# A change to a kernel

A Trainium2 kernel in raw Bass. Each change is traced through the code before it is run; then its result is given, and at the end why.

## The inputs

The reference program's inputs, by name, type and shape:

~~~text
x: float32 [16, 128, 128]
cond_1024: float32 [16, 128]
L0_cond_Wx: float32 [128, 512]
L0_cond_Wh: float32 [128, 512]
L0_cond_b: float32 [512]
L0_attn_W_theta: float32 [32, 128]
L0_attn_W_phi: float32 [32, 128]
L0_attn_W_g: float32 [128, 128]
L0_cond2_Wx: float32 [128, 512]
L0_cond2_Wh: float32 [128, 512]
L0_cond2_b: float32 [512]
L0_ffn_W1: float32 [128, 512]
L0_ffn_b1: float32 [512]
L0_ffn_W2: float32 [512, 128]
L0_ffn_b2: float32 [128]
~~~

## The kernel

This version passes the check below. Parts that the changes do not touch are left out, as marked.

~~~python
import math
from contextlib import ExitStack
import concourse.bass as bass
from concourse import mybir
def build(nc, x, cond, l1_wx, l1_wh, l1_b, w_theta, w_phi, w_g,
          l2_wx, l2_wh, l2_b, f_w1, f_b1, f_w2, f_b2, out):
    f32 = mybir.dt.float32
    bf16 = mybir.dt.bfloat16
    f16 = mybir.dt.float16
    ALU = mybir.AluOpType
    ACT = mybir.ActivationFunctionType
    NB, T, D = x.shape
    H = D
    LAT = w_theta.shape[0]
    P = 128
    CH = P // NB
    NCH = T // CH
    ITER = NCH // 2
# ... lines 19 to 25 stand in the diff
    SC_OUT = 1.0 / math.sqrt(D)
    Z_UNIT = 2.0 ** 10
    W_LOW, W_HIGH = 2.0 ** 8, 2.0 ** 18
    i32 = mybir.dt.int32
    EXPONENT = 0x7F800000
    ctx = ExitStack()
    with ctx:
        def sb(name, shape, dt=f32):
            return ctx.enter_context(nc.sbuf_tensor(name, shape, dt))
        def ps(name):
            return ctx.enter_context(nc.psum_tensor(name, [P, 512], f32))
        def sem(name):
            return ctx.enter_context(nc.semaphore(name))
        x_rows = sb("x_rows", [P, 2, D])
        xT = sb("xT", [P, NCH + 1, P])
        x2T = sb("x2T", [P, NCH + 1, P])
        xin = sb("xin", [P, 2, P])
        xres = sb("xres", [P, 2, P])
        ident = sb("ident", [P, P])
        ones = sb("ones", [P, P])
        wx = [sb(f"wx{n}", [P, 4 * H]) for n in (1, 2)]
        wh = [sb(f"wh{n}", [P, 4 * H]) for n in (1, 2)]
        bias = [sb(f"bias{n}", [P, 4 * H]) for n in (1, 2)]
# ... lines 49 to 54 left out
        w_pow = sb("w_pow", [P, 1])
        w_inv = sb("w_inv", [P, 1])
        units = sb("units", [P, 2])
        exponent = sb("exponent", [P, 1], i32)
# ... lines 59 to 64 stand in the diff
        wtp = sb("wtp", [P, 2, D])
        wg_rows = sb("wg_rows", [P, D])
        proj = sb("proj", [P, 2, D])
        w1 = sb("w1", [P, NJ * P])
        w2 = sb("w2", [P, NJ, D])
        b1 = sb("b1", [P, NJ])
        b2 = sb("b2", [P, D])
        fgate = sb("fgate", [P, NB])
        ogate = sb("ogate", [P, NB])
        scan = sb("scan", [P, 98])
        h_hi = sb("h_hi", [P, STEPS, NB], f16)
        h_lo = sb("h_lo", [P, STEPS, NB], f16)
        warm = sb("warm", [P, 1])
        warm_w = sb("warm_w", [P, P], bf16)
        warm_x = sb("warm_x", [P, 512], bf16)
        zeros = sb("zeros", [P, 2 * P], bf16)
        ring = sb("ring", [P, STEPS, NB])
        hist = sb("hist", [P, 2, P])
        hist_late = sb("hist_late", [P, NB, T - STEPS])
        rows = sb("rows", [P, 2, 2 * D])
        rows_t = sb("rows_t", [P, NB, 2 * D])
        rows0 = sb("rows0", [P, D])
        proj_at = sb("proj_at", [P, D])
        queries = sb("queries", [P, 2 * P])
        batch_of = sb("batch_of", [NB, P])
        same_batch = sb("same_batch", [P, 2 * P])
        scores = sb("scores", [P, 2 * P])
        p_batch = sb("p_batch", [P, NB, D])
# ... lines 93 to 99 stand in the diff
        c_psum = c_scan.rearrange("p (b k) -> p b k", k=3)[:, :, 2]
        scan_mul, scan_add = scan[:, 0:3 * NB], scan[:, 3 * NB + 1:6 * NB + 1]
        gi_slots = scan[:, 2:6 * NB + 2].rearrange("p (g b k) -> p g b k", g=2, k=3)[:, :, :, 0]
        fc_slots = scan_add.rearrange("p (b k) -> p b k", k=3)[:, :, 2]
        ident_ready = sem("ident_ready")
        weights2_loaded = sem("weights2_loaded")
        cond_loaded = sem("cond_loaded")
        rows_loaded = [sem("rows_loaded0"), sem("rows_loaded1")]
        x_transposed = sem("x_transposed")
# ... lines 109 to 114 left out
        consts_ready = sem("consts_ready")
# ... lines 116 to 125 left out
        rows_kept = sem("rows_kept")
        f_ready = [sem("f_ready1"), sem("f_ready2")]
        gi_ready = [sem("gi_ready1"), sem("gi_ready2")]
        o_ready = [sem("o_ready1"), sem("o_ready2")]
        f_done = [sem("f_done1"), sem("f_done2")]
# ... lines 131 to 137 left out
        o_done = [sem("o_done1"), sem("o_done2")]
        c_ready = [sem("c_ready1"), sem("c_ready2")]
        h_ready = [sem("h_ready1"), sem("h_ready2")]
        hi_ready = [sem("hi_ready1"), sem("hi_ready2")]
# ... lines 142 to 147 stand in the diff
        outer_ready = sem("outer_ready")
        p_kept = sem("p_kept")
        late_attn_ready = sem("late_attn_ready")
        batch_ready = sem("batch_ready")
# ... lines 152 to 154 left out
        scores_kept = sem("scores_kept")
        rows0_ready = sem("rows0_ready")
        rows0_kept = sem("rows0_kept")
        early_attn_ready = sem("early_attn_ready")
        x2_first = sem("x2_first")
        x2_done = sem("x2_done")
        xin_loaded = [sem("xin_loaded0"), sem("xin_loaded1")]
        xres_loaded = [sem("xres_loaded0"), sem("xres_loaded1")]
        x2_projected = sem("x2_projected")
# ... lines 164 to 167 left out
        y_copied = sem("y_copied")
        y_stored = [sem("y_stored0"), sem("y_stored1")]
        block = ctx.enter_context(nc.Block())
        def gate_cols(g):
            return slice(g * H, (g + 1) * H)
        x_ctb = x.rearrange("b (c t) d -> c t b d", t=CH)
        out_tb = out.rearrange("b (c t) d -> c t b d", t=CH)
# ... lines 175 to 182 left out
        def part(layer, which, g):
            return wh_parts[layer][:, which, gate_cols(g)]
        def rest_of_first(g):
            nc.vector.scalar_tensor_tensor(out=part(0, 1, g), in0=wh[0][:, gate_cols(g)], scalar=w_unit(0),
                                           in1=part(0, 0, g), op0=ALU.mult, op1=ALU.subtract
                                           ).then_inc(parts_ready[0], 1)
        PARTS = [2 + 3, 3 + 2]
# ... lines 190 to 194 left out
        def _(sp):
# ... lines 196 to 198 left out
            sp.dma_start(bias[0][0:1, :], l1_b.unsqueeze(0)).then_inc(bias1_loaded, 16)
# ... lines 200 to 202 left out
            def move_rows(c, slot):
                sp.wait_ge(rows_kept, c + 3 + (c == NCH - 1))
                sp.dma_start(rows_t[c * CH:(c + 1) * CH, :, :], rows[:, slot, :]).then_inc(rows_moved[slot], 16)
            for c in range(NCH):
                if c < NCH - 1:
                    sp.wait_ge(x_transposed, c + 1)
                    sp.dma_start(x_rows[:, c % 2, :], x_ctb[min(c + 2, NCH - 1)]).then_inc(rows_loaded[c % 2], 16)
                if c >= 1:
                    move_rows(c - 1, c % 2)
            move_rows(NCH - 1, 0)
# ... lines 213 to 217 left out
            sp.wait_ge(x2_done, NB // 2)
            def bring(i, half):
                c = i * 2 + half
                sp.wait_ge(y_ready, c)
                sp.dma_start(xres[:, half:half + 1, :], x2T[:, bass.ds(c, 1), :]).then_inc(xres_loaded[half], 16)
                sp.wait_ge(x2_projected, c)
                sp.dma_start(xin[:, 1 - half:2 - half, :], x2T[:, bass.ds(c + 1, 1), :]
                             ).then_inc(xin_loaded[1 - half], 16)
            def store(c, slot, count):
                sp.wait_ge(y_copied, count + 1)
                sp.dma_start(out_tb[c], y_sb[:, slot, :]).then_inc(y_stored[slot], 16)
            sp.dma_start(xres[:, 1, :], x2T[:, 1, :]).then_inc(xres_loaded[1], 16)
            store(0, 0, 2)
            with sp.Fori(1, ITER) as i:
                bring(i, 0)
                c1 = sp.snap(i * 2 - 1)
                sp.wait_ge(y_copied, c1 + 3)
                sp.dma_start(out_tb[bass.ds(c1, 1)].rearrange("o t b d -> (o t) b d"), y_sb[:, 1, :]
# ... lines 236 to 238 left out
                sp.wait_ge(y_copied, c2 + 3)
                sp.dma_start(out_tb[bass.ds(c2, 1)].rearrange("o t b d -> (o t) b d"), y_sb[:, 0, :]
                             ).then_inc(y_stored[0], 16)
            store(NCH - 1, 1, NCH + 1)
            for slot in range(2):
                sp.wait_ge(y_stored[slot], 16 * (NCH // 2 + 1 + slot))
        @block.gpsimd
        def _(pool):
# ... lines 247 to 255 left out
            nc.gpsimd.memset(bias[1][:], 0.0).then_inc(bias2_cleared, 1)
            pool.wait_ge(bias2_cleared, 1)
            pool.dma_start(bias[1][0:1, :], l2_b.unsqueeze(0)).then_inc(weights2_loaded, 16)
            pool.dma_start(wx[1][:], l2_wx).then_inc(weights2_loaded, 16)
            pool.dma_start(wh[1][:], l2_wh).then_inc(wh2_loaded, 16)
            pool.dma_start(w1[:], f_w1).then_inc(weights2_loaded, 16)
            pool.dma_start(w2[:], f_w2.rearrange("(j p) d -> p j d", p=P)).then_inc(weights2_loaded, 16)
            pool.dma_start(b1[:], f_b1.rearrange("(j p) -> p j", p=P),
                           allow_slow_non_contiguous=True).then_inc(weights2_loaded, 16)
# ... lines 265 to 291 stand in the diff
            def keep_warm(bank, n):
                for _ in range(n):
                    nc.tensor.matmul(bank[:, :], warm_w[:], warm_x[:], start=True, stop=True)
# ... lines 295 to 308 stand in the diff
                        for part in range(2):
                            last = nc.tensor.matmul(step_out(p, t, g), wh_parts[layer][:, part, gate_cols(g)],
                                                    h[:, (s - 1) % STEPS, :],
                                                    start=False, stop=True, skip_group_check=True)
                    return last
                pe.wait_ge(h_ready[layer], count)
                nc.tensor.matmul(step_out(p, t, GF), whf[layer][:], ring[:, (s - 1) % STEPS, :],
                                 start=False, stop=True, skip_group_check=True).then_inc(f_ready[layer], 1)
                pe.wait_ge(hi_ready[layer], count)
# ... lines 318 to 329 stand in the diff
            pe.wait_ge(consts_ready, 1)
            keep_warm(bankV, 6)
            pe.wait_ge(ident_ready, 2)
            pe.wait_ge(rows_loaded[0], 16)
            nc.tensor.transpose(bankU[:, 0:P], x_rows[:, 0, :], ident[:]).then_inc(x_transposed, 1)
            pe.wait_ge(cond_loaded, 16)
            nc.tensor.transpose(bankY[:, 0:NB], cond_rows[:], ident[0:NB, 0:NB]).then_inc(cond_transposed, 1)
            pe.wait_ge(bias_ready, 1)
            bias_gate(0, 0, GG)
            pe.wait_ge(wh1_loaded, 16)
            pe.wait_ge(h0_kept, 1)
            bias_gate(0, 0, GI)
            initial(0, GI)
            top_product(0, gibank[1][:, 0:P])
            pe.wait_ge(wh_ready, 1)
            initial(0, GG)
            pe.wait_ge(xT_kept, 1)
            pe.wait_ge(wx1_loaded, 16)
# ... lines 348 to 360 stand in the diff
            nc.tensor.matmul(bankY[:, 2 * P:3 * P], wtp[:, 0, :], wtp[:, 1, :], start=True, stop=True)
            nc.tensor.transpose(bankY[:, P:2 * P], wg_rows[:], ident[:])
            pe.wait_ge(batch_ready, 1)
            nc.tensor.matmul(bankY[:, 3 * P:4 * P], batch_of[:], batch_of[:], start=True, stop=True
                             ).then_inc(proj_ready, 1)
            pe.wait_ge(ring_cleared, 2)
            def row_products(half, bank):
                nc.tensor.matmul(bank[:, 0:2 * D], ring[:, CH * half:CH * half + CH, :].rearrange("p t b -> p (t b)"),
                                 proj[:].rearrange("p a n -> p (a n)"), start=True, stop=True).then_inc(rows_ready, 1)
            def score_products(c0, keys, q0, n):
                return nc.tensor.matmul(bankY[:, 2 * P + c0:2 * P + c0 + n], keys, queries[:, q0:q0 + n],
                                        start=True, stop=True)
# ... lines 373 to 378 stand in the diff
                    pe.wait_ge(rows_loaded[1 - p], i * 16 + 16 * (p + 1))
                    nc.tensor.transpose(bankU[:, 0:P], x_rows[:, 1 - p, :], ident[:]).then_inc(x_transposed, 1)
                if s == 2 and first:
                    pe.wait_ge(rows_kept, 1)
                    pe.sem_inc(rows_ready, 1)
                if t == 0 and not (first and s == 0):
# ... lines 385 to 392 stand in the diff
                                     ).then_inc(queries_ready, 1)
                if t == 4:
                    pe.wait_ge(queries_kept, i * 2 + (p + 1))
# ... lines 396 to 450 stand in the diff
                if q >= 1:
                    pe.wait_ge(p_kept, q)
                for k in range(2):
                    last = nc.tensor.matmul(bankU[:, P * k:P * k + P],
                                            rows_t[:, 2 * q + k, 0:D], rows_t[:, 2 * q + k, D:2 * D],
                                            start=True, stop=True)
                last.then_inc(outer_ready, 1)
# ... lines 458 to 481 stand in the diff
                                        ring[:, CH * half:CH * half + CH, :].rearrange("p t b -> p (t b)"),
                                        start=True, stop=True)
            def ffn_down(j):
                return nc.tensor.matmul(bankY[:, 0:D], relu[:, j, :], w2[:, j, :], start=False, stop=(j == NJ - 1))
# ... lines 486 to 512 stand in the diff
                    for j in (2 * s - 20, 2 * s - 19):
# ... lines 514 to 524 stand in the diff
                    ffn_down(0)
                    ffn_down(1)
                if s == 15:
# ... lines 528 to 546 stand in the diff
                        for j in range(2, 4):
                            last = ffn_up(1 - p, j)
                        last.then_inc(hidden_ready, 1)
                    if t == 2:
                        pe.wait_ge(xres_loaded[1 - p], i * 16 + 16)
                        pe.wait_ge(y_copied, c + 1)
# ... lines 553 to 557 left out
                    if t == 5:
                        pe.wait_ge(relu_done, c * 4 + 4)
                        ffn_down(2)
# ... lines 561 to 573 stand in the diff
            pe.wait_ge(hi_ready[1], T)
            for j in range(NJ):
                ffn_up(1, j, UP_BANKS[j]).then_inc(hidden_ready, 1)
            for j in range(NJ):
                if j % 2 == 0:
                    pe.wait_ge(relu_done, 4 * NCH + 1 + j // 2)
                else:
                    pe.wait_ge(relu_act_done, 1 + j // 2)
                last = ffn_down(j)
            last.then_inc(y_ready, 1)
        @block.scalar
        def _(act):
# ... lines 586 to 590 left out
            nc.scalar.mul(xT[:, 0, :], bankU[:, 0:P], Z_UNIT).then_inc(xT_kept, 1)
            act.wait_ge(cond_transposed, 1)
            nc.scalar.mul(h0[:], bankY[:, 0:NB], Z_UNIT).then_inc(h0_kept, 1)
            def high_parts(layer):
                nc.scalar.mul(wh_parts[layer][:, 0, :], wh[layer][:], w_unit(layer)).then_inc(parts_ready[layer], 1)
            def keep_proj(k):
                if k == 0:
                    act.wait_ge(proj_ready, 1)
                    act.wait_ge(scale_made[0], SCALED)
                    nc.scalar.mul(proj[:, 0, :], bankY[:, 0:P], pair_back(0))
                    nc.scalar.mul(proj[:, 1, :], bankY[:, P:2 * P], h_back(0))
                else:
                    nc.scalar.mul(proj_at[:], bankY[:, 2 * P:3 * P], pair_back(0)).then_inc(rows_kept, 1)
            def set_layer2(s):
                if s == 4:
                    act.wait_ge(weights2_loaded, 96)
                    nc.scalar.mul(wx[1][:, 0:3 * H], wx[1][:, 0:3 * H], Z_UNIT).then_inc(set2_ready, 1)
                if s == 5:
                    nc.scalar.mul(wx[1][:, gate_cols(GG)], wx[1][:, gate_cols(GG)], 2.0 * Z_UNIT).then_inc(set2_ready, 1)
                    nc.scalar.mul(bias[1][:, gate_cols(GG)], bias[1][:, gate_cols(GG)], 2.0).then_inc(set2_ready, 1)
                if s == 6:
                    act.wait_ge(scale_made[1], 2)
                    nc.scalar.mul(wh[1][:, gate_cols(GG)], wh[1][:, gate_cols(GG)], 2.0).then_inc(set2_ready, 1)
# ... lines 614 to 619 left out
                if s == 14:
                    nc.scalar.mul(whf[1][:], wh[1][:, gate_cols(GF)], w_unit(1)).then_inc(parts_ready[1], 1)
                if s == 15:
                    nc.scalar.mul(w1[:], w1[:], h_back(1)).then_inc(set2_ready, 1)
            def step(layer, s, n, first=False, opening=False):
                p, t = s // CH, s % CH
                n1 = n + 1
                if opening:
# ... lines 628 to 634 stand in the diff
                    act.wait_ge(scale_made[0], SCALED - 2)
                    high_parts(0)
                act.wait_ge(gi_ready[layer], n1)
                nc.scalar.activation(gi_slots,
# ... lines 639 to 645 stand in the diff
                                     scale=0.5).then_inc(h_inputs[layer], 1)
            def keep_rows(slot, i, c, bank=bankY):
# ... lines 648 to 655 stand in the diff
                    nc.scalar.mul(xT[:, bass.ds(c, 1), :].rearrange("p c n -> p (c n)"),
                                  bankU[:, 0:P], Z_UNIT).then_inc(xT_kept, 1)
                if t == 2 and s == 2 and first:
                    act.wait_ge(rows_cleared, 1)
                    nc.scalar.copy(same_batch[:].rearrange("p (c n) -> p c n", c=2),
                                   bankY[:, 3 * P:4 * P].unsqueeze(1).broadcast_to([P, 2, P])).then_inc(rows_kept, 1)
                elif t == 2:
                    keep_rows(p, i, i * 2 + p)
                if t == 3:
                    act.wait_ge(queries_ready, i * 2 + (p + 1))
                    nc.scalar.copy(queries[:], bankU[:, 0:2 * P]).then_inc(queries_kept, 1)
            for s in range(STEPS):
                step(0, s, s, first=s == 0, opening=s == 0)
                beside1(0, s, first=True)
# ... lines 670 to 689 stand in the diff
                    nc.scalar.copy(p_batch[:, 2 * q:2 * q + 2, :].rearrange("p a n -> p (a n)"),
                                   bankU[:, 0:2 * D]).then_inc(p_kept, 1)
# ... lines 692 to 697 stand in the diff
                                     bias=b1[:, j:j + 1]).then_inc(relu_act_done, 1)
        @block.vector
        def _(dve):
            nc.vector.memset(warm_w[:], 1.0)
            nc.vector.memset(warm_x[:], 1.0).then_inc(consts_ready, 1)
            nc.vector.memset(bias[0][:], 0.0).then_inc(bias1_cleared, 1)
            nc.vector.memset(ones[:], Z_UNIT)
            nc.vector.memset(zeros[:], 0.0).then_inc(consts_ready, 1)
            nc.vector.memset(ring[:, CH:STEPS, :], 0.0).then_inc(ring_cleared, 1)
# ... lines 707 to 711 left out
            nc.vector.tensor_copy(batch_of[:].rearrange("p (t b) -> p t b", b=NB),
                                  ident[0:NB, 0:NB].unsqueeze(1).broadcast_to([NB, CH, NB])).then_inc(batch_ready, 1)
# ... lines 714 to 746 left out
            def fills_of(layer, made):
                dve.wait_ge(scale_made[layer], made)
                nc.vector.tensor_scalar(unit_fill[layer][:], ones[:, 0:NB], h_unit(layer), 1.0 / Z_UNIT,
# ... lines 750 to 754 left out
            nc.vector.tensor_scalar(bias[0][:, gate_cols(GG)], bias[0][:, gate_cols(GG)], 2.0, None,
# ... lines 756 to 758 left out
            nc.vector.tensor_scalar(wh[0][:, gate_cols(GG)], wh[0][:, gate_cols(GG)], 2.0, None,
                                    ALU.mult).then_inc(wh_ready, 1)
            dve.wait_ge(wx1_loaded, 16)
            nc.vector.tensor_scalar(wx[0][:, gate_cols(GG)], wx[0][:, gate_cols(GG)], 2.0, None,
                                    ALU.mult).then_inc(wx_ready, 1)
            top_of(0, gibank[1][:, 0:P])
# ... lines 765 to 768 left out
            nc.vector.tensor_scalar(whf[0][:], wh[0][:, gate_cols(GF)], w_unit(0), None,
# ... lines 770 to 772 left out
            rest_of_first(GG)
            def step(layer, s, n, first=False, opening=False):
                n1 = n + 1
                if not opening:
                    dve.wait_ge(f_done[layer], n1)
                    nc.vector.tensor_tensor(out=fc_slots, in0=fgate[:], in1=c_psum,
                                            op=ALU.mult).then_inc(scan_inputs[layer], 1)
                dve.wait_ge(scan_inputs[layer], n * 2 + 2)
                nc.vector.tensor_tensor_scan(out=c_scan, data0=scan_mul, data1=scan_add, initial=0.0,
                                             op0=ALU.mult, op1=ALU.add).then_inc(c_ready[layer], 1)
                if first:
                    rest_of_first(GI)
                dve.wait_ge(o_done[layer], n1)
                nc.vector.tensor_tensor(out=ogate_h[:], in0=ogate[:], in1=unit_fill[layer][:],
                                        op=ALU.mult).then_inc(h_inputs[layer], 1)
                dve.wait_ge(h_inputs[layer], n * 2 + 2)
                nc.vector.tensor_tensor(out=ring[:, s, :], in0=tanhc, in1=ogate_h[:],
                                        op=ALU.mult).then_inc(h_ready[layer], 1)
                nc.vector.tensor_tensor(out=h_hi[:, s, :], in0=tanhc, in1=ogate_h[:],
                                        op=ALU.mult).then_inc(hi_ready[layer], 1)
                dve.wait_ge(hi_ready[layer], n1)
                nc.vector.tensor_tensor(out=h_lo[:, s, :], in0=ring[:, s, :], in1=h_hi[:, s, :],
                                        op=ALU.subtract).then_inc(lo_ready[layer], 1)
                if first:
                    rest_of_first(GO)
            def keep_scores(n):
                nc.vector.tensor_tensor(out=scores[:, 0:n], in0=bankY[:, 2 * P:2 * P + n], in1=same_batch[:, 0:n],
                                        op=ALU.mult).then_inc(scores_kept, 1)
            def early_x2(c):
                dve.wait_ge(early_attn_ready, c + 1)
                nc.vector.scalar_tensor_tensor(out=x2T[:, c, :], in0=xT[:, c, :], scalar=1.0 / Z_UNIT,
                                               in1=bankV[:, P * c:P * c + P], op0=ALU.mult, op1=ALU.add
                                               ).then_inc(x2_first, 1)
            def beside1(i, s):
                p, t = s // CH, s % CH
                if t == 5:
                    dve.wait_ge(scores_ready, i * 2 + (p + 1))
                    keep_scores(2 * P)
                if t == CH - 1:
                    kept = ring[:, CH * p:CH * p + CH, :]
                    if isinstance(i, int):
                        out = hist[:, p, :].rearrange("p (t b) -> p t b", b=NB)
                    else:
                        out = hist_late[:, :, bass.ds(i * STEPS + (p * CH - STEPS), CH)].rearrange("p b t -> p t b")
                    nc.vector.tensor_copy(out, kept).then_inc(hist_done, 1)
# ... lines 818 to 821 left out
            for s in range(STEPS):
                step(0, s, s, first=s == 0, opening=s == 0)
                beside1(0, s)
# ... lines 825 to 833 left out
                if s == 4:
                    top_of(1, bankU[:, 2 * P:3 * P])
# ... lines 836 to 847 left out
            with dve.Fori(1, ITER) as i:
                for s in range(STEPS):
                    step(0, s, i * STEPS + s)
                    beside1(i, s)
            dve.wait_ge(scores_ready, NCH + 1)
            keep_scores(P)
            dve.wait_ge(lo_ready[0], T)
            nc.vector.memset(fc_slots, 0.0).then_inc(scan_inputs[1], 1)
            early_x2(0)
            dve.wait_ge(scale_made[1], SCALED + 2)
            def late_x2(q):
# ... lines 859 to 865 stand in the diff
                return tile[:, 2:NCH, :].rearrange("p c (t b) -> p b c t", b=NB)
            dve.sem_inc(y_copied, 2)
            dve.sem_inc(relu_done, 4)
            def relu_block(j, bank=bankU):
                nc.vector.tensor_scalar(relu[:, j, :], bank[:, P * j:P * j + P],
                                        b1[:, j:j + 1], 0.0, ALU.add, ALU.max).then_inc(relu_done, 1)
            for s in range(STEPS):
                step(1, s, s, opening=s == 0)
                if s == 0:
                    dve.wait_ge(scores_ready, NCH + 2)
# ... lines 876 to 887 left out
                if s == 15:
                    dve.wait_ge(y_stored[0], 16)
                    dve.wait_ge(y_ready, 2)
                    nc.vector.tensor_tensor(out=y_sb[:, 0, :], in0=bankY[:, 0:D], in1=b2[:],
                                            op=ALU.add).then_inc(y_copied, 1)
            with dve.Fori(1, ITER) as i:
                for s in range(STEPS):
                    p, t = s // CH, s % CH
                    step(1, s, i * STEPS + s)
# ... lines 897 to 904 left out
                    if t == 6:
                        dve.wait_ge(y_stored[1 - p], i * 16 + 16)
                        dve.wait_ge(y_ready, c + 1)
                        nc.vector.tensor_tensor(out=y_sb[:, 1 - p, :], in0=bankY[:, 0:D], in1=b2[:],
                                                op=ALU.add).then_inc(y_copied, 1)
            for j in (0, 2):
                dve.wait_ge(hidden_ready, NCH + 1 + j)
                relu_block(j, UP_BANKS[j])
            dve.wait_ge(y_stored[1], 16 * ITER + 16)
            dve.wait_ge(y_ready, NCH + 1)
            nc.vector.tensor_tensor(out=y_sb[:, 1, :], in0=bankY[:, 0:D], in1=b2[:], op=ALU.add).then_inc(y_copied, 1)
# ... lines 916 to 933 left out
~~~

## The check

Each version is built for the chip and then run in the instruction-level simulator with its race detector on. The run must end, and the outputs must be finite and agree with the reference within bounds. A version can fail by a data race, a semaphore race, a deadlock, NaN or inf, wrong values, a read of memory that it has not written, or a refusal by the build. The simulator fills memory that was never written with NaN and refuses most reads of bytes that still belong to an earlier tile. The race detector takes semaphore waits and drains, with what follows from them, as order. Queue order serves between TensorE's matmuls and transposes, except in the row-tile case below; on another engine it does not order a compute instruction's write after an earlier compute instruction's read, whatever the distance. It also counts as data races, when nothing orders them, two engines on one PSUM bank and 32-partition quadrant, reads included; two matmuls from different row tiles of one tiling mode into one bank and quadrant; and two Pool instructions in which different Q7 cores both read or both write the same 16 partitions, the cores being counted from each operand's start partition. A wait on an engine's compute instruction covers its earlier compute instructions. Most reads of SBUF or PSUM bytes last written under another tensor's name are refused, padding included.

## Change 1, to the kernel above

~~~diff
--- before.py
+++ after.py
@@ -19,7 +19,7 @@
     STEPS = 2 * CH
     NJ = f_w1.shape[1] // P
     WARM1 = [0, 0, 0, 0, 1, 3, 1, 3]
-    WARM2 = [1, 1, 0, 1, 1, 1, 1, 1]
+    WARM2 = [0, 2, 1, 2, 2, 2, 2, 3]
     GI, GF, GO, GG = range(4)
     GATES = [GF, GG, GI, GO]
     GINNER = [GG, GI]
@@ -59,6 +59,7 @@
         scale = [sb(f"scale{n}", [P, 4]) for n in (1, 2)]
         unit_fill = [sb(f"unit_fill{n}", [P, NB]) for n in (1, 2)]
         ogate_h = sb("ogate_h", [P, NB])
+        o_bias = [sb(f"o_bias{n}", [P, P]) for n in (1, 2)]
         wh_parts = [sb(f"wh_parts{n}", [P, 2, 4 * H], f16) for n in (1, 2)]
         wh_rest = sb("wh_rest", [P, 4 * H])
         whf = [sb(f"whf{n}", [P, H]) for n in (1, 2)]
@@ -93,7 +94,7 @@
         relu = sb("relu", [P, NJ, P])
         y_sb = sb("y_sb", [P, 2, D])
         gibank = [ps("gibank0"), ps("gibank1")]
-        fobank = [ps("fobank0"), ps("fobank1")]
+        fbank = [ps("fbank0"), ps("fbank1")]
         cell = ps("cell")
         bankU, bankV, bankY = ps("bankU"), ps("bankV"), ps("bankY")
         c_scan, tanhc = cell[:, 0:3 * NB], cell[:, 3 * NB:4 * NB]
@@ -142,6 +143,8 @@
         lo_ready = [sem("lo_ready1"), sem("lo_ready2")]
         parts_ready = [sem("parts_ready1"), sem("parts_ready2")]
         hist_done = sem("hist_done")
+        o_bias_ready = sem("o_bias_ready")
+        o_seeded = sem("o_seeded")
         rows_ready = sem("rows_ready")
         rows_cleared = sem("rows_cleared")
         rows_moved = [sem("rows_moved0"), sem("rows_moved1")]
@@ -265,27 +268,26 @@
             pool.dma_start(b2[:], f_b2.unsqueeze(0).broadcast_to([P, D])).then_inc(weights2_loaded, 16)
             nc.gpsimd.memset(x2T[:, NCH, :], 0.0).then_inc(set2_ready, 1)
             nc.gpsimd.memset(rows[:, 0, :], 0.0).then_inc(rows_cleared, 1)
-        UP_BANKS = [bankU, cell, gibank[0], fobank[0]]
+        UP_BANKS = [bankU, cell, gibank[0], fbank[0]]
         @block.tensor
         def _(pe):
             def gate_out(p, g):
-                if g in (GF, GO):
-                    c0 = P * (g == GO)
-                    return fobank[p][:, c0:c0 + P]
+                if g == GF:
+                    return fbank[p][:, 0:P]
+                if g == GO:
+                    return bankV[:, (2 + p) * P:(3 + p) * P]
                 return gibank[p][:, 0:2 * P].rearrange("p (t g b) -> p t g b", g=2, b=NB)[:, :, GINNER.index(g), :]
             def step_out(p, t, g):
                 if g in (GF, GO):
-                    c0 = P * (g == GO) + NB * t
-                    return fobank[p][:, c0:c0 + NB]
+                    return gate_out(p, g)[:, NB * t:NB * t + NB]
                 c0 = (2 * t + GINNER.index(g)) * NB
                 return gibank[p][:, c0:c0 + NB]
             def moving(tile, g):
                 return tile if g in (GF, GO) else tile.rearrange("p (t b) -> p t b", b=NB)
-            def bias_gate(layer, p, g, start=None):
+            def bias_gate(layer, p, g):
                 return nc.tensor.matmul(gate_out(p, g), bias[layer][:, gate_cols(g)],
                                         moving(ones[:, :], g),
-                                        start=g in (GF, GG) if start is None else start,
-                                        stop=False, skip_group_check=True)
+                                        start=g in (GF, GG), stop=False, skip_group_check=True)
             def project_gate(layer, p, g, tile):
                 return nc.tensor.matmul(gate_out(p, g), wx[layer][:, gate_cols(g)], moving(tile, g),
                                         start=False, stop=False, skip_group_check=True)
@@ -295,14 +297,15 @@
             def initial(layer, g):
                 return nc.tensor.matmul(step_out(0, 0, g), wh[layer][:, gate_cols(g)], h0[:], start=False,
                                         stop=True, skip_group_check=True)
-            def add_zeros(n):
+            def add_zeros(n, layer, count):
+                pe.wait_ge(o_done[layer], count)
                 for _ in range(n):
                     nc.tensor.matmul(bankV[:, :], zeros[:, 0:P], warm_x[:], start=False, stop=True,
                                      skip_group_check=True)
             def top_product(layer, out, made=2):
                 pe.wait_ge(scale_made[layer], made)
                 nc.tensor.matmul(out, ones[:], w_diag[:], start=True, stop=True).then_inc(top_ready[layer], 1)
-            def step(layer, s, count, filler=1, o_parts=None, between=None):
+            def step(layer, s, count, o_parts=None, seeded=None):
                 p, t = s // CH, s % CH
                 def passes(h, gs):
                     for g in gs:
@@ -318,12 +321,10 @@
                 passes(h_hi, [GG, GI])
                 pe.wait_ge(lo_ready[layer], count)
                 passes(h_lo, [GG, GI]).then_inc(gi_ready[layer], 1)
-                if between:
-                    between()
-                add_zeros(filler)
                 if o_parts:
                     pe.wait_ge(parts_ready[layer], o_parts)
-                pe.wait_ge(f_done[layer], count + 1)
+                if seeded is not None:
+                    pe.wait_ge(o_seeded, seeded)
                 passes(h_hi, [GO])
                 passes(h_lo, [GO]).then_inc(o_ready[layer], 1)
             first_two = hist[:, 0:2, :].rearrange("p c n -> p (c n)")
@@ -348,13 +349,12 @@
             project_gate(0, 0, GI, xT[:, 0, :])
             pe.wait_ge(wx_ready, 1)
             project_gate(0, 0, GG, xT[:, 0, :]).then_inc(gi_ready[0], 1)
-            bias_gate(0, 0, GO, start=True)
+            pe.wait_ge(consts_ready, 2)
+            nc.tensor.matmul(bankV[:, :], zeros[:, 0:P], warm_x[:], start=True, stop=True, skip_group_check=True)
+            bias_gate(0, 0, GO)
             initial(0, GO)
             project_gate(0, 0, GO, xT[:, 0, :]).then_inc(o_ready[0], 1)
-            pe.wait_ge(consts_ready, 2)
-            nc.tensor.matmul(bankV[:, :], zeros[:, 0:P], warm_x[:], start=True, stop=True, skip_group_check=True)
-            pe.wait_ge(o_done[0], 1)
-            bias_gate(0, 0, GF, start=False)
+            bias_gate(0, 0, GF)
             project_gate(0, 0, GF, xT[:, 0, :]).then_inc(f_ready[0], 1)
             pe.wait_ge(attn_w_loaded, 48)
             nc.tensor.matmul(bankY[:, 0:P], wtp[:, 1, :], wtp[:, 0, :], start=True, stop=True)
@@ -373,6 +373,8 @@
             def early_attention(values, c0, q0, n):
                 return nc.tensor.matmul(bankV[:, q0:q0 + n], values, scores[:, c0:c0 + n],
                                         start=False, stop=True, skip_group_check=True)
+            def rhs(i, p):
+                return xT[:, bass.ds(i * 2 + (p + 1), 1), :].rearrange("p c n -> p (c n)")
             def beside1(i, s, first=False, last=False):
                 p, t = s // CH, s % CH
                 if t == 0:
@@ -385,8 +387,11 @@
                     pe.wait_ge(rows_kept, i * 2 + (p + 1))
                     row_products(1 - p, bankY)
                 if t in (0, 1):
-                    for g in (GATES[0:1], GATES[1:])[t]:
+                    for g in (GATES[0:1], GATES[1:3])[t]:
                         bias_gate(int(last), 1 - p, g)
+                if s == 1 and first:
+                    pe.wait_ge(o_done[0], 2)
+                    bias_gate(0, 1, GO).then_inc(o_bias_ready, 1)
                 if t == 2:
                     pe.wait_ge(xT_kept, i * 2 + (p + 2))
                     nc.tensor.matmul(bankU[:, 0:2 * P], proj_at[:], first_two, start=True, stop=True
@@ -396,55 +401,65 @@
                     pe.wait_ge(rows_kept, i * 2 + (p + 2))
                     score_products(0, ring[:, CH * (1 - p):CH * (2 - p), :].rearrange("p t b -> p (t b)"), 0, 2 * P
                                    ).then_inc(scores_ready, 1)
-                if t == 3 and last:
+                if t == 2 and not last:
+                    project_gate(0, 1 - p, GF, rhs(i, p))
+                if t == 3:
                     for g in GATES[1:]:
-                        initial(1, g)
-                if t in (2, 3) and not last:
-                    rhs = xT[:, bass.ds(i * 2 + (p + 1), 1), :].rearrange("p c n -> p (c n)")
-                    for g in (GATES[0:1], GATES[1:])[t - 2]:
-                        project_gate(0, 1 - p, g, rhs)
-                if t == 6:
-                    pe.wait_ge(scores_kept, i * 2 + (p + 1))
-                    early_attention(rows[:, p, D:2 * D], 0, 0, 2 * P)
+                        if g == GO:
+                            pe.wait_ge(o_seeded, i * 2 + (p + 1))
+                            pe.wait_ge(o_done[0], i * STEPS + (s + 1))
+                        if last:
+                            initial(1, g)
+                        else:
+                            project_gate(0, 1 - p, g, rhs(i, p))
                 if s == 5 and first:
                     pe.wait_ge(scale_made[1], 5)
                 keep_warm(bankU, WARM1[t])
+                if t == 6:
+                    pe.wait_ge(scores_kept, i * 2 + (p + 1))
+                    pe.wait_ge(o_done[0], i * STEPS + (s + 1))
+                    early_attention(rows[:, p, D:2 * D], 0, 0, 2 * P)
+                elif t not in (0, 1, 3):
+                    add_zeros(1, 0, i * STEPS + (s + 1))
             for s in range(STEPS):
                 if s == 1:
                     pe.wait_ge(parts_ready[0], 4)
                 if s > 0:
-                    step(0, s, s, o_parts=PARTS[0] if s == 1 else None)
+                    step(0, s, s, o_parts=PARTS[0] if s == 1 else None, seeded={2: 1, CH + 1: 2}.get(s))
                 beside1(0, s, first=True)
                 if s == 4:
                     top_product(1, bankU[:, 2 * P:3 * P], 4)
+                if s == 7:
+                    pe.wait_ge(weights2_loaded, 96)
+                    nc.tensor.matmul(bankU[:, 0:P], bias[1][:, gate_cols(GO)], ones[:], start=True, stop=True
+                                     ).then_inc(o_bias_ready, 1)
             with pe.Fori(1, ITER - 1) as i:
                 for s in range(STEPS):
-                    step(0, s, i * STEPS + s)
+                    step(0, s, i * STEPS + s, seeded=i * 2 + (s // CH + 1) if s % CH == 1 else None)
                     beside1(i, s)
             for s in range(STEPS):
                 if s == CH:
                     pe.wait_ge(set2_ready, SET2)
-                step(0, s, (ITER - 1) * STEPS + s)
+                step(0, s, (ITER - 1) * STEPS + s, seeded=NCH - 1 + s // CH if s % CH == 1 else None)
                 beside1(ITER - 1, s, last=s >= CH)
             last_keys = ring[:, CH:STEPS, :].rearrange("p t b -> p (t b)")
             pe.wait_ge(h_ready[0], T)
             score_products(0, last_keys, 0, P).then_inc(scores_ready, 1)
             nc.tensor.matmul(bankU[:, D:2 * D], last_keys, proj[:, 1, :], start=True, stop=True
                              ).then_inc(rows_ready, 1)
-            nc.tensor.matmul(fobank[1][:, 0:D], last_keys, proj[:, 0, :], start=True, stop=True).then_inc(rows_ready, 1)
+            nc.tensor.matmul(fbank[1][:, 0:D], last_keys, proj[:, 0, :], start=True, stop=True).then_inc(rows_ready, 1)
             for g in GINNER:
                 bias_gate(1, 1, g)
             pe.wait_ge(scores_kept, NCH + 1)
             pe.wait_ge(rows_kept, NCH + 2)
             early_attention(rows[:, 0, D:2 * D], 0, 0, P).then_inc(early_attn_ready, 1)
             pe.wait_ge(rows_kept, NCH + 3)
-            for g in (GF, GO):
-                bias_gate(1, 1, g)
+            bias_gate(1, 1, GF)
             pe.wait_ge(x2_first, 1)
             project_gate(1, 0, GG, x2T[:, 0, :])
             project_gate(1, 0, GI, x2T[:, 0, :]).then_inc(gi_ready[1], 1)
+            project_gate(1, 0, GO, x2T[:, 0, :]).then_inc(o_ready[1], 1)
             project_gate(1, 0, GF, x2T[:, 0, :]).then_inc(f_ready[1], 1)
-            project_gate(1, 0, GO, x2T[:, 0, :]).then_inc(o_ready[1], 1)
             pe.sem_inc(x2_projected, 1)
             pe.wait_ge(parts_ready[1], PARTS[1])
             def outer_pair(q):
@@ -458,24 +473,13 @@
             LATE = T - STEPS
             def attend_pair(q):
                 pe.wait_ge(p_kept, q + 1)
-                if q >= 2:
-                    pe.wait_ge(x2_done, q - 1)
+                if q >= 1:
+                    pe.wait_ge(x2_done, q)
                 for k in range(2):
-                    last = nc.tensor.matmul((bankV, bankY)[q % 2][:, LATE * k:LATE * k + LATE],
+                    last = nc.tensor.matmul(bankY[:, LATE * k:LATE * k + LATE],
                                             p_batch[:, 2 * q + k, :],
                                             hist_late[:, 2 * q + k, :], start=True, stop=True)
                 last.then_inc(late_attn_ready, 1)
-            def between_passes(s):
-                def work():
-                    if s == 4:
-                        pe.wait_ge(x2_first, 2)
-                    if 4 <= s < CH:
-                        last = project_gate(1, 1, GATES[s - 4], x2T[:, 1, :])
-                        if s == CH - 1:
-                            last.then_inc(x2_projected, 1)
-                    if CH <= s < CH + 4:
-                        bias_gate(1, 0, GATES[s - CH])
-                return work
             def ffn_up(half, j, bank=bankU):
                 return nc.tensor.matmul(bank[:, P * j:P * j + P],
                                         w1[:, j * P:j * P + P],
@@ -486,27 +490,38 @@
             def residual(x2):
                 return nc.tensor.matmul(bankY[:, 0:D], x2, ident[:], start=True, stop=False)
             for s in range(STEPS):
+                if s == 2:
+                    pe.wait_ge(x2_first, 2)
                 if s > 0:
-                    step(1, s, s, filler=int(s < 2 or s > 12), between=between_passes(s))
+                    step(1, s, s, seeded={4: NCH + 1, 12: NCH + 2}.get(s))
                 if s == 0:
                     nc.tensor.matmul(bankU[:, 0:D], hist[:, 0, :], proj[:, 1, :], start=True, stop=True
                                      ).then_inc(rows0_ready, 1)
                     score_products(0, last_keys, P, P)
                     score_products(P, hist[:, 0, :], P, P).then_inc(scores_ready, 1)
+                if s == 1:
+                    keep_warm(bankY, 2)
+                    pe.wait_ge(rows0_kept, 1)
+                    pe.wait_ge(scores_kept, NCH + 2)
+                    pe.wait_ge(o_done[1], 2)
+                    early_attention(rows[:, 0, D:2 * D], 0, P, P)
+                    early_attention(rows0[:], P, P, P).then_inc(early_attn_ready, 1)
                 if s == 2:
                     pe.wait_ge(rows_moved[1], 16 * (ITER + 1))
                     pe.wait_ge(rows_moved[0], 16 * (ITER + 2))
                 if 2 <= s < 2 + NB // 2:
                     outer_pair(s - 2)
-                if s == 1:
-                    pe.wait_ge(rows0_kept, 1)
-                    pe.wait_ge(scores_kept, NCH + 2)
-                    early_attention(rows[:, 0, D:2 * D], 0, P, P)
-                    early_attention(rows0[:], P, P, P).then_inc(early_attn_ready, 1)
-                if s == 4:
-                    pe.wait_ge(x2_first, 2)
+                if s in (2, 3):
+                    for g in (GATES[0:1], GATES[1:3])[s - 2]:
+                        project_gate(1, 1, g, x2T[:, 1, :])
                 if 4 <= s < 4 + NB // 2:
                     attend_pair(s - 4)
+                if s == 4:
+                    pe.wait_ge(o_seeded, NCH + 1)
+                    pe.wait_ge(o_done[1], 5)
+                    project_gate(1, 1, GO, x2T[:, 1, :]).then_inc(x2_projected, 1)
+                if s in (8, 9, 12):
+                    bias_gate(1, 0, {8: GF, 9: GG, 12: GI}[s])
                 if s in (10, 11):
                     if s == 10:
                         pe.wait_ge(p_kept, NB // 2)
@@ -514,11 +529,15 @@
                         last = ffn_up(0, j)
                     if s == 11:
                         last.then_inc(hidden_ready, 2)
+                if s == 12:
+                    pe.wait_ge(x2_done, NB // 2)
+                    project_gate(1, 0, GF, x2T[:, 2, :])
+                    project_gate(1, 0, GG, x2T[:, 2, :])
                 if s == 13:
-                    pe.wait_ge(x2_done, NB // 2)
-                    for g in GATES:
-                        last = project_gate(1, 0, g, x2T[:, 2, :])
-                    last.then_inc(x2_projected, 1)
+                    project_gate(1, 0, GI, x2T[:, 2, :])
+                    pe.wait_ge(o_seeded, NCH + 2)
+                    pe.wait_ge(o_done[1], 14)
+                    project_gate(1, 0, GO, x2T[:, 2, :]).then_inc(x2_projected, 1)
                 if s == 14:
                     residual(x2T[:, 0, :])
                     pe.wait_ge(relu_done, 4 + 2)
@@ -528,19 +547,16 @@
                     pe.wait_ge(relu_done, 4 + 4)
                     ffn_down(2)
                     ffn_down(3).then_inc(y_ready, 2)
-                if s in (2, 3):
-                    keep_warm(bankY, 2)
-                if s == 12:
-                    pe.wait_ge(x2_done, NB // 2 - 1)
-                    keep_warm(bankV, 2)
-                if s >= 14:
-                    keep_warm(bankV, 1)
+                if s in (2, 13, 14, 15):
+                    add_zeros(1, 1, s + 1)
             with pe.Fori(1, ITER) as i:
                 for s in range(STEPS):
                     p, t = s // CH, s % CH
-                    step(1, s, i * STEPS + s)
+                    step(1, s, i * STEPS + s, seeded=i * 2 + (p + NCH + 1) if t == 1 else None)
                     c = i * 2 + p
                     if t == 0:
+                        pe.wait_ge(y_copied, c + 1)
+                        keep_warm(bankY, 2)
                         for j in range(2):
                             ffn_up(1 - p, j)
                     if t == 1:
@@ -561,13 +577,16 @@
                         ffn_down(3).then_inc(y_ready, 1)
                     if t == 2:
                         pe.wait_ge(xin_loaded[1 - p], i * 16 + 16)
-                    if t in (2, 3, 6, 7):
-                        g = {2: GF, 3: GG, 6: GI, 7: GO}[t]
+                    if t in (2, 3, 6):
+                        g = {2: GF, 3: GG, 6: GI}[t]
                         bias_gate(1, 1 - p, g)
-                        last = project_gate(1, 1 - p, g, xin[:, 1 - p, :])
+                        project_gate(1, 1 - p, g, xin[:, 1 - p, :])
                     if t == 7:
-                        last.then_inc(x2_projected, 1)
-                    keep_warm(bankV, WARM2[t])
+                        pe.wait_ge(o_seeded, c + (NCH + 1))
+                        pe.wait_ge(o_done[1], i * STEPS + (s + 1))
+                        project_gate(1, 1 - p, GO, xin[:, 1 - p, :]).then_inc(x2_projected, 1)
+                    if WARM2[t]:
+                        add_zeros(WARM2[t], 1, i * STEPS + (s + 1))
             pe.wait_ge(xres_loaded[1], 16 * (ITER + 1))
             pe.wait_ge(y_copied, NCH + 1)
             residual(xres[:, 1, :])
@@ -628,7 +647,7 @@
                     act.sem_inc(f_done[layer], 1)
                 else:
                     act.wait_ge(f_ready[layer], n1)
-                    nc.scalar.activation(fgate[:], fobank[p][:, NB * t:NB * t + NB],
+                    nc.scalar.activation(fgate[:], fbank[p][:, NB * t:NB * t + NB],
                                          ACT.Sigmoid, scale=1.0 / Z_UNIT).then_inc(f_done[layer], 1)
                 if first:
                     act.wait_ge(wh_ready, 1)
@@ -639,7 +658,7 @@
                                      gibank[p][:, 2 * NB * t:2 * NB * (t + 1)].rearrange("p (g b) -> p g b", g=2),
                                      ACT.Tanh, scale=0.5 / Z_UNIT).then_inc(scan_inputs[layer], 1)
                 act.wait_ge(o_ready[layer], n1)
-                nc.scalar.activation(ogate[:], fobank[p][:, P + NB * t:P + NB * t + NB],
+                nc.scalar.activation(ogate[:], bankV[:, (2 + p) * P + NB * t:(2 + p) * P + NB * t + NB],
                                      ACT.Sigmoid, scale=1.0 / Z_UNIT).then_inc(o_done[layer], 1)
                 act.wait_ge(c_ready[layer], n1)
                 nc.scalar.activation(tanhc, c_psum, ACT.Tanh,
@@ -648,8 +667,21 @@
                 act.wait_ge(rows_moved[slot], i * 16 + 16)
                 act.wait_ge(rows_ready, c + 1)
                 nc.scalar.copy(rows[:, slot, :], bank[:, 0:2 * D]).then_inc(rows_kept, 1)
-            def beside1(i, s, first=False):
+            def keep_bias(layer, out):
+                act.wait_ge(o_bias_ready, layer + 1)
+                kept = nc.scalar.copy(o_bias[layer][:], out)
+                if layer == 0:
+                    kept.then_inc(o_seeded, 1)
+            def seed_o(layer, p):
+                nc.scalar.copy(bankV[:, (3 - p) * P:(4 - p) * P], o_bias[layer][:]).then_inc(o_seeded, 1)
+            def beside1(i, s, first=False, last=False):
                 p, t = s // CH, s % CH
+                if first and s == 1:
+                    keep_bias(0, bankV[:, 3 * P:4 * P])
+                if first and s == 7:
+                    keep_bias(1, bankU[:, 0:P])
+                if t == 0 and not (first and s == 0):
+                    seed_o(int(last), p)
                 if t == 1:
                     c = at(act, i * 2 + (p + 1))
                     act.wait_ge(x_transposed, i * 2 + (p + 2))
@@ -670,20 +702,25 @@
                 if s < 2:
                     keep_proj(s)
                 set_layer2(s)
-            with act.Fori(1, ITER) as i:
+            with act.Fori(1, ITER - 1) as i:
                 for s in range(STEPS):
                     step(0, s, i * STEPS + s)
                     beside1(i, s)
+            for s in range(STEPS):
+                step(0, s, (ITER - 1) * STEPS + s)
+                beside1(ITER - 1, s, last=s >= CH)
             act.wait_ge(rows_moved[0], ITER * 16 + 16)
             act.wait_ge(rows_ready, NCH + 1)
             nc.scalar.copy(rows[:, 0, D:2 * D], bankU[:, D:2 * D]).then_inc(rows_kept, 1)
             act.wait_ge(rows_ready, NCH + 2)
-            nc.scalar.copy(rows[:, 0, 0:D], fobank[1][:, 0:D]).then_inc(rows_kept, 1)
+            nc.scalar.copy(rows[:, 0, 0:D], fbank[1][:, 0:D]).then_inc(rows_kept, 1)
             for s in range(STEPS):
                 step(1, s, s, opening=s == 0)
                 if s == 0:
                     act.wait_ge(rows0_ready, 1)
                     nc.scalar.copy(rows0[:], bankU[:, 0:D]).then_inc(rows0_kept, 1)
+                if s in (3, 11):
+                    seed_o(1, s // CH)
                 if 2 <= s < 2 + NB // 2:
                     q = s - 2
                     act.wait_ge(outer_ready, q + 1)
@@ -692,6 +729,8 @@
             with act.Fori(1, ITER) as i:
                 for s in range(STEPS):
                     step(1, s, i * STEPS + s)
+                    if s % CH == 0:
+                        seed_o(1, s // CH)
             for j in (1, 3):
                 act.wait_ge(hidden_ready, NCH + 1 + j)
                 nc.scalar.activation(relu[:, j, :], UP_BANKS[j][:, P * j:P * j + P], ACT.Relu,
@@ -859,7 +898,7 @@
                 dve.wait_ge(late_attn_ready, q + 1)
                 nc.vector.scalar_tensor_tensor(out=late(x2T)[:, 2 * q:2 * q + 2],
                                                in0=late(xT)[:, 2 * q:2 * q + 2], scalar=1.0 / Z_UNIT,
-                                               in1=(bankV, bankY)[q % 2][:, 0:2 * (T - STEPS)].rearrange(
+                                               in1=bankY[:, 0:2 * (T - STEPS)].rearrange(
                                                    "p (b c t) -> p b c t", b=2, t=CH),
                                                op0=ALU.mult, op1=ALU.add).then_inc(x2_done, 1)
             def late(tile):
~~~

### Trace

1. Hunks in order.
 - `WARM2` takes new filler counts.
 - `o_bias` adds two [P,P] fp32 SBUF tiles.
 - `fobank` becomes `fbank`, which of the gates holds the forget gate only.
 - Semaphores `o_bias_ready` and `o_seeded` are added.
 - `gate_out`/`step_out` put gate GO in `bankV` columns (2+p)P to (3+p)P.
 - `add_zeros` now waits on `o_done`.
 - `step` loses `between`, the filler and `pe.wait_ge(f_done[layer], count + 1)`, and gains `seeded`.
 - The prologue zeroes `bankV` before the first GO matmuls.
 - Layer 1 `beside1` on TensorE gains GO waits, fillers and a bias product at s = 1.
 - At s = 7 a product goes to `bankU[:, 0:P]`.
 - Layer 2 drops `between_passes`, and late attention uses `bankY` only.
 - ScalarE gains `keep_bias` and `seed_o`, and peels its last layer 1 trip.
 - VectorE's `late_x2` reads `bankY`.

2. Prologue. `zeros` times `warm_x` with `start=True` covers all 512 columns of `bankV`, so every column is 0 with its written-bit set. `bias_gate(0, 0, GO)` has `start=False` (only GF and GG start) and adds onto 0. `consts_ready` 2 covers both constants. GF opens `fbank[0]` with `start=True`, which is legal because GO has left that bank.

3. Does a ScalarE seed survive the next matmul? The Trainium skill's PSUM page says ScalarE writes neither set nor clear the bits, and a matmul without `first_mm` adds where the bit is set. Nothing printed issues `start=True` on `bankV` after the prologue: late attention and `keep_warm(bankV, ...)` left that bank in layer 2, and the early `keep_warm(bankV, 6)` comes before the zeroing. So seeds accumulate.

4. `o_seeded` counts, layer 1. `keep_bias(0, ...)` at s = 1 makes 1, `seed_o(0, 1)` at s = 8 makes 2, and trip i = 1 makes 3 and 4. TensorE asks 1 at s = 2, 2 at s = 9, `i * 2 + 1` = 3 at i = 1, s = 1. The peeled trip asks NCH-1 and NCH, one seed per chunk. Layer 2: s = 3 gives NCH+1, s = 11 gives NCH+2, i = 1, s = 0 gives NCH+3, and `i * 2 + (p + NCH + 1)` = NCH+3. All agree.

5. Is `bankV` kept apart between TensorE and ScalarE? With `f_done` gone, step s still waits `h_ready` s. VectorE raises that after `dve.wait_ge(o_done[layer], n1)`, so the GO read of the preceding step is finished. Seeds come later than `o_done`, but at t = 0 TensorE touches no `bankV` afterwards until step t = 1 waits `seeded`. In layer 2 the seeds at s = 3 and 11 are met by waits at s = 4 and 12; `WARM2[0]` is 0. `pe.wait_ge(o_done[0], 2)` closes the bias product at s = 1 against the GO read.

6. `bankV` against VectorE. `early_x2(0)` reads after `early_attn_ready`; TensorE waits `x2_first` 1 before its next `bankV` matmul. For `early_x2(1)`, `pe.wait_ge(x2_first, 2)` stands before step 2. ScalarE's next read waits for `o_ready`, later than that. Closed.

7. Deadlock in the first trips? At s = 7 TensorE waits `weights2_loaded` 96: six DMAs of 16, issued by Pool, give exactly 96. ScalarE `keep_bias(1, ...)` waits `o_bias_ready` 2: one from s = 1, one from s = 7. No cycle is seen.

8. Removed `f_done` wait: what else did it order? ScalarE's f activation for step s follows all its work beside step s-1, so the old wait covered any ScalarE reading beside step s-1. The new reads there are `seed_o` (closed by `seeded`), `keep_bias(0, ...)` (closed by `seeded` 1) and `keep_bias(1, bankU[:, 0:P])`.

9. Is the last one closed? TensorE at s = 7 finishes `beside1(0, 7)`, writes `bankU[:, 0:P]` and raises `o_bias_ready`. ScalarE at s = 7, after its tanh, runs `act.wait_ge(o_bias_ready, layer + 1)` and `nc.scalar.copy(o_bias[layer][:], out)`. For layer 1 no increment follows: `if layer == 0: kept.then_inc(o_seeded, 1)`.

10. TensorE's next `bankU` write is in `beside1(0, 8)`, t = 0: `nc.tensor.transpose(bankU[:, 0:P], x_rows[:, 1 - p, :], ident[:])`, the same columns. Waits between, all printed:
 - `h_ready[0]` 8, `hi_ready[0]` 8, `lo_ready[0]` 8: VectorE's step 7, which depends on ScalarE's `o_done` 8 and its tanh increment on `h_inputs`. Both precede `keep_bias(1)` on ScalarE.
 - `seeded` at s = 8: the dictionary holds 2 and 9 only, so none.
 - `o_parts`: only at s = 1.
 - `rows_loaded[0]` ≥ 32: the DMA issued at c = 0 after `x_transposed` 1, long before.
 The wait `rows_kept` 2 comes after the transpose, and covers s = 2 work anyway.

11. Could the `o_done` in `add_zeros` serve? At t = 7, s = 7 it asks `o_done` 8, before the s = 7 product itself and before the copy. At t = 0 no filler runs. The first TensorE wait that covers the copy is `h_ready` 9 or `o_seeded` 2 at s = 9, both after the transpose. The read and the later write are therefore unordered on one bank, all four quadrants and identical bytes. The PSUM page says TensorE against ScalarE on one bank and quadrant raises a collision.

12. Remaining places, briefly. `bankY` in layer 2: `attend_pair` waits `x2_done` q for q ≥ 1, after VectorE's read; `score_products` values at s = 0 are kept before, as s = 1 waits `scores_kept` NCH+2 (although `keep_warm(bankY, 2)` stands before that wait at s = 1, while VectorE may be reading the scores from `bankY`). At s = 1 that `keep_warm` writes all of `bankY` after step 1's `h_ready[1]` 1, whereas `keep_scores` runs on VectorE after its step 0. Nothing printed orders the two, so scores might also be overwritten: a second race.

13. Weighing: two unordered PSUM pairs, both detectable by missing order whatever the timing. The one met first is at layer 1, s = 8: the transpose into `bankU` against ScalarE's copy of the layer 2 output-gate bias. No deadlock or build refusal appears earlier. The forecast is a data race.

Verdict before the run: it fails with a data race (chance of passing: 4 in 100).

### Result

The version failed with a data race.

~~~text
PsumBankConflict: PSUM bank conflict (core 0): PE WRITE(bankU) and the earlier Activation READ(bankU) both use PSUM bank 5, partitions 0-31, and nothing orders them: the earlier instruction is Activation instruction #49 and engine PE is only synchronized with Activation instructions through #48.
Prior Instruction I-2198 : ACT TensorCopy wait:S[o_bias_ready]>=2 out=[dt.float32@o_bias2_set:[[128, 128], [1, 128]]] in=[dt.float32@bankU_set:[[512, 128], [1, 128]]] 
Current Instruction I-432 :  PE Matmult wait:S[rows_loaded0]>=32 out=[dt.float32@bankU_set:[[512, 128], [1, 128]]] in=[dt.float32@ident_set:[[128, 128], [1, 128]], dt.float32@x_rows_set:[[256, 128], [1, 128]]] start_tensor_calc=True stop_tensor_calc=True is_transpose=True tile_size=(128, 128) tile_position=(0, 0)  update:S[x_transposed]++1
~~~

## Trying a fix

Steps 9 to 11 found it: Activation #49 is `keep_bias(1, bankU[:, 0:P])`, the PE write the s = 8 transpose waiting `rows_loaded0` 32. `o_bias_ready` can count the copy without moving `o_seeded`. Step 12's `keep_warm(bankY, 2)` precedes its `scores_kept` wait and moves below it.

~~~diff
--- before.py
+++ after.py
@@ -427,4 +427,6 @@
                 if s > 0:
                     step(0, s, s, o_parts=PARTS[0] if s == 1 else None, seeded={2: 1, CH + 1: 2}.get(s))
+                if s == CH:
+                    pe.wait_ge(o_bias_ready, 3)
                 beside1(0, s, first=True)
                 if s == 4:
@@ -501,7 +503,7 @@
                     score_products(P, hist[:, 0, :], P, P).then_inc(scores_ready, 1)
                 if s == 1:
-                    keep_warm(bankY, 2)
                     pe.wait_ge(rows0_kept, 1)
                     pe.wait_ge(scores_kept, NCH + 2)
+                    keep_warm(bankY, 2)
                     pe.wait_ge(o_done[1], 2)
                     early_attention(rows[:, 0, D:2 * D], 0, P, P)
@@ -673,4 +675,6 @@
                 if layer == 0:
                     kept.then_inc(o_seeded, 1)
+                else:
+                    kept.then_inc(o_bias_ready, 1)
             def seed_o(layer, p):
                 nc.scalar.copy(bankV[:, (3 - p) * P:(4 - p) * P], o_bias[layer][:]).then_inc(o_seeded, 1)
~~~

`o_bias_ready` reaches 3 only after the copy out of `bankU`, so the transpose follows it; ScalarE's own wait for 2 precedes its increment, and the copy needs nothing from TensorE beyond s = 7, so no cycle forms. The filler into `bankY` now follows the score read. The main risk is a hidden fault: `x2_first` 2 is now awaited before step 2, and the place of the second `early_x2` is left out. Chance of passing: 80 in 100.

The patched version passed the check.

The pass confirms that waiting for `o_bias_ready` 3 orders the transpose after the copy, and shows that the early `x2_first` 2 wait does not deadlock; the patched version was not run on a chip. The patch cures the fault and gives up the overlap of TensorE's next work at s = 8 with that copy; its second edit also lets the two layer 2 fillers start only after the `rows0_kept` and `scores_kept` waits. The `keep_warm(bankY, 2)` move was not tested alone, and its `keep_scores` call stands in left-out lines.

## Why change 1 failed

The deciding rule is the check's: two engines on one PSUM bank and quadrant need an order. The Trainium skill's PSUM page says such overlap raises `PSUM_COLLISION` and can give wrong reads, so a chip is exposed whenever the two overlap.

The transpose also stands in the passing kernel, where this copy did not exist. There `pe.wait_ge(f_done[layer], count + 1)` made the output-gate passes of step 8, and so the transpose behind them, follow ScalarE's work beside step 7.

The trace in hindsight. The forecast was right. Steps 9 to 11 decided it. One detail of step 8 is false without bearing on the verdict: it lists `seed_o` among the new reads, but `seed_o` reads SBUF and writes `bankV`. Step 12's second race, `keep_warm(bankY, 2)` ahead of the `scores_kept` wait, was not reached by the failing run. The patched version has the call after that wait, so its pass does not show whether the detector would have reported it. That step leans partly on left-out lines, since the `keep_scores` call after the `NCH + 2` wait is not printed. The failing run does not test the seed and bank orders of steps 3 to 6 beyond s == 8; the patched version's pass supports them, as it leaves those lines unchanged.

To carry over. When a change removes a cross-engine wait and adds a PSUM read on the other engine, check that another engine's next access to that bank and quadrant follows a wait that covers the read. That wait may be on the read's own increment or, directly or through a third engine, on a later compute instruction of the reading engine. Here no wait between the product at s = 7 and the transpose reached the copy.
